# A change to a kernel

A Trainium2 kernel in raw Bass. Each change is traced through the code before it is run; then its result is given, and at the end why.

## The inputs

From the reference program:

~~~python
kernel_name = 'mk_prb_d2_jaxref_r8_9b33fd'
~~~

The reference program's inputs, by name, type and shape:

~~~text
L0_attn_x: float32 [16, 256, 128]
L0_attn_proj_mat: float32 [8, 128]
L0_attn_wq: float32 [128, 128]
L0_attn_bq: float32 [128]
L0_attn_wk: float32 [128, 128]
L0_attn_bk: float32 [128]
L0_attn_wv: float32 [128, 128]
L0_attn_bv: float32 [128]
L0_attn_wo: float32 [128, 128]
L0_attn_bo: float32 [128]
L0_attn_ln1_g: float32 [128]
L0_attn_ln1_b: float32 [128]
L0_attn_w1: float32 [128, 512]
L0_attn_b1: float32 [512]
L0_attn_w2: float32 [512, 128]
L0_attn_b2: float32 [128]
L0_attn_ln2_g: float32 [128]
L0_attn_ln2_b: float32 [128]
L0_ffn_Wqkv: float32 [6, 128, 3072]
L0_ffn_q_scale: float32 [6, 64]
L0_ffn_k_scale: float32 [6, 64]
L0_ffn_Wo: float32 [6, 1024, 128]
L0_ffn_ln_g: float32 [6, 128]
L0_ffn_ln_b: float32 [6, 128]
L0_ffn_W1: float32 [6, 128, 682]
L0_ffn_b1: float32 [6, 682]
L0_ffn_W2: float32 [6, 341, 128]
L0_ffn_b2: float32 [6, 128]
L1_attn_attention_mask: int32 [8, 512]
L1_attn_Wq: float32 [128, 128]
L1_attn_bq: float32 [128]
L1_attn_Wk: float32 [128, 128]
L1_attn_bk: float32 [128]
L1_attn_Wv: float32 [128, 128]
L1_attn_bv: float32 [128]
L1_attn_Wd: float32 [128, 128]
L1_attn_bd: float32 [128]
L1_attn_gamma: float32 [128]
L1_attn_beta: float32 [128]
L1_ffn_W_gate: float32 [128, 8]
L1_ffn_W_in: float32 [8, 128, 512]
L1_ffn_b_in: float32 [8, 512]
L1_ffn_W_out: float32 [8, 512, 128]
L1_ffn_b_out: float32 [8, 128]
~~~

## The kernel

This version passes the check below. Parts that the changes do not touch are left out, as marked.

~~~python
from contextlib import ExitStack
import numpy as np
import concourse.bass as bass
from concourse import mybir
F32 = mybir.dt.float32
F32R = mybir.dt.float32r
BF16 = mybir.dt.bfloat16
I32 = mybir.dt.int32
U32 = mybir.dt.uint32
ALU = mybir.AluOpType
ACT = mybir.ActivationFunctionType
AX = mybir.AxisListType.X
B, N, D = 16, 256, 128
P = 128
DEPTH, HEADS, DH, WIN = 6, 16, 64, 32
# ... lines 16 to 18 left out
HCH = -(-HID // P)
# ... lines 20 to 22 left out
RAWW = QKVW + 4 * DH
# ... lines 24 to 26 left out
O_VEC = O_W2 + HCH * P
V_G, V_B, V_B1, V_B2 = 0, 1, 2, 2 + 2 * HCH
LW = O_VEC + 2 + 2 * HCH + 1
# ... lines 30 to 35 left out
def after(eng, sem, count):
    if not isinstance(count, int) or count > 0:
        eng.wait_ge(sem, count)
# ... lines 39 to 47 left out
def layers_phase(nc, layer_qk, layer_w, consts, XF, RAW, raw_in, x_attn, slots, xs):
    ctx = ExitStack()
    with ctx:
        def sb(name, shape, dt=F32):
            return ctx.enter_context(nc.sbuf_tensor(name, shape, dt))
        def sem(name):
            return ctx.enter_context(nc.semaphore(name))
        W = sb("layer_w", [P, LW])
# ... lines 56 to 72 left out
        IDENT = sb("ident", [P, P])
        IDR = sb("ident_r", [P, P], F32R)
        MEAN = sb("mean_sel", [P, P])
        ZS, ZC, XN = sb("y_shifted", [P, N]), sb("y_centered", [P, N]), sb("y_normed", [P, N])
        DG = sb("rstd_diag", [P, 2, P])
        ZQ = DG
        GG = sb("gate", [P, HCH, N])
        NMX = sb("neg_max", [P, 8], F32R)
        SM, RS = sb("row_sum", [P, 8]), sb("row_rsum", [P, 8])
        NCOL = 66
        ARG, YR, RT = sb("rsqrt_arg", [P, NCOL]), sb("rsqrt_val", [P, NCOL]), sb("rsqrt_tmp", [P, NCOL])
        SS = sb("qk_sumsq", [P, 64])
        TINY = sb("tiny", [P, 2])
        RN = [sb(f"rnorm{i}", [P, NCOL]) for i in range(2)]
# ... lines 87 to 89 left out
        TP, S, A, X = ps("ps_qk_t"), ps("ps_scores"), ps("ps_attention"), ps("ps_tail")
# ... lines 91 to 93 left out
        setup, w_hi, w_lo, cs_built = sem("setup"), sem("qkv_w_hi_done"), sem("qkv_w_lo_done"), sem("cs_built")
# ... lines 95 to 122 left out
        def _(sp):
            sp.dma_start(ROT[:].rearrange("p a b c d -> p (a b c d)"), consts["rotary"]).then_inc(const_in, 16)
            sp.dma_start(MASK[:].rearrange("p a b -> p (a b)"), consts["mask"]).then_inc(const_in, 16)
            sp.dma_start(IDENT[:], consts["ident"]).then_inc(const_in, 16)
            sp.dma_start(W[:, O_WO:O_W1], layer_w[0, :, O_WO:O_W1]).then_inc(wo_in, 16)
            sp.dma_start(W[:, O_W1:LW], layer_w[0, :, O_W1:LW]).then_inc(w_in, 16)
            sp.wait_ge(w_lo, 3)
            sp.wait_ge(cs_built, 1)
            sp.dma_start(RAW[:], layer_qk[1]).then_inc(raw_in, 16)
# ... lines 132 to 162 left out
            def turn(layer, j):
# ... lines 164 to 168 left out
                if j == B and more(layer):
# ... lines 170 to 172 left out
                    sp.dma_start(RAW[:], layer_qk[layer + 2]).then_inc(raw_in, 16)
                    sp.wait_ge(wo_mm, projected)
                    sp.dma_start(W[:, O_WO:O_W1], layer_w[layer + 1, :, O_WO:O_W1]).then_inc(wo_in, 16)
                if j == B + 2 and more(layer):
                    sp.wait_ge(resid2, layer * B + 2 * B)
                    sp.dma_start(W[:, O_W1:LW], layer_w[layer + 1, :, O_W1:LW]).then_inc(w_in, 16)
            turns(sp, lambda: None, turn)
# ... lines 180 to 186 stand in the diff
            mm = nc.tensor.matmul
            def project(m, t, x, bank, done):
                for half in range(2):
                    out, o = bank[:, 512 * half:512 * half + 512], x * INNER + 512 * half
# ... lines 191 to 403 left out
            pe.wait_ge(setup, NSETUP)
# ... lines 405 to 409 left out
        def _(act):
            a = nc.scalar.activation
            def weights_high(layer, x, sem, used):
                o = slice(x * INNER, (x + 1) * INNER)
                act.wait_ge(raw_in, layer * 16 + 16)
                after(act, sem, used)
                a(HI[:, o], RAW[:, o], ACT.Copy).then_inc(w_hi, 1)
            def high_part(m):
                if m.live:
                    after(act, proj_v, m.n * 2 - 2)
                    act.wait_ge(resid2, m.n + 1)
                    a(XHI[m.p][0:64, :], XF[0:64, m.b, :], ACT.Copy).then_inc(x_hi, 1)
                    a(XHI[m.p][64:P, 1:N], XF[64:P, m.b, 0:N - 1], ACT.Copy).then_inc(x_hi, 1)
# ... lines 423 to 427 left out
            def q_t_out(g):
                if g.live:
                    act.wait_ge(tq_mm, g.n + 1)
                    after(act, scores, g.n - 3)
                    a(QT[:, 4 * g.half:4 * g.half + 4, g.t * P:(g.t + 1) * P], TP[:].rearrange("p (c k) -> p c k", k=P),
                      ACT.Copy).then_inc(qt_out, 1)
            def k_t_out(g):
# ... lines 435 to 441 left out
                for h in range(2):
                    r = slice(DH * h, DH * h + DH)
                    a(KD[r, h, 4 * g.half:4 * g.half + 4, base:base + P], TP[r, :].rearrange("p (c k) -> p c k", k=P),
                      ACT.Copy).then_inc(kt_out, 1)
            def mask_in(g):
                if g.live:
# ... lines 448 to 450 left out
                    a(S[:].rearrange("p (c k) -> p c k", k=P), MASK[:, g.t:g.t + 1, :].broadcast_to([P, 4, P]), ACT.Copy).then_inc(masked, 1)
            def exps(g):
                if g.live:
# ... lines 454 to 456 left out
                    a(E[:, g.k % 2, :], S[:], ACT.Exp, scale=8.0).then_inc(exped, 1)
            def probs_t_out(g):
                if g.live:
                    act.wait_ge(pt_mm, g.n + 1)
                    after(act, pv_mm, g.n)
                    a(PT[:], A[:], ACT.Copy).then_inc(pt_out, 1)
            def out_t_out(g):
                if g.live:
                    act.wait_ge(ot_mm, g.n + 1)
                    after(act, wo_half if g.half == 0 else wo_mm, g.m.n)
                    a(OT[:, 4 * g.half:4 * g.half + 4, g.t * P:(g.t + 1) * P], A[:].rearrange("p (c k) -> p c k", k=P),
                      ACT.Copy).then_inc(ot_out, 1)
            def values_out(m, t):
                if m.live:
                    act.wait_ge(proj_v, m.n * 2 + t + 1)
                    after(act, v2_in, m.n * V2DMA - V2DMA + V2TILE0 if t == 0 else m.n * V2DMA)
                    a(VT[:, t].rearrange("p h c e -> p (h c e)"), PJ[0][:], ACT.Copy).then_inc(v_out, 1)
# ... lines 474 to 477 left out
            def scale_bias(m):
                if m.live:
                    act.wait_ge(normed, m.n + 1)
                    a(XN[:], XN[:], ACT.Identity, scale=W[:, O_VEC + V_G:O_VEC + V_G + 1],
                      bias=W[:, O_VEC + V_B:O_VEC + V_B + 1]).then_inc(affine, 1)
            def gate(m, j):
                if m.live:
                    if j == 0:
                        after(act, w2_mm, m.n)
                    act.wait_ge(w1_mm, m.n * HCH + j + 1)
                    a(GG[:, j, :], W1B[j][:, N:2 * N], ACT.Gelu,
                      bias=W[:, O_VEC + V_B1 + HCH + j:O_VEC + V_B1 + HCH + j + 1]).then_inc(gated, 1)
            def first():
                act.sem_inc(resid2, B)
# ... lines 492 to 494 left out
                act.wait_ge(setup, 2)
                a(KD[:].rearrange("p h c k -> p (h c) k"), ZS[:, 0:1].unsqueeze(2).broadcast_to((P, 16, KW)), ACT.Copy).then_inc(prepared, 1)
                act.wait_ge(setup, NSETUP)
# ... lines 498 to 550 left out
        def _(pool):
            tt = nc.gpsimd.tensor_tensor
            def low_part(m, before):
# ... lines 554 to 558 left out
                tt(XLO[m.p][0:64, :], XF[0:64, m.b, :], XHI[m.p][0:64, :].bitcast(F32), ALU.subtract).then_inc(x_lo, 1)
                tt(XLO[m.p][64:P, 1:N], XF[64:P, m.b, 0:N - 1], XHI[m.p][64:P, 1:N].bitcast(F32), ALU.subtract).then_inc(x_lo, 1)
                pool.wait_ge(x_lo, m.n * 2 + 2)
            def weights_low(layer, x):
                o = slice(x * INNER, (x + 1) * INNER)
                pool.wait_ge(w_hi, layer * 3 + x + 1)
                tt(LO[:, o], RAW[:, o], HI[:, o].bitcast(F32), ALU.subtract).then_inc(w_lo, 1)
# ... lines 566 to 570 left out
            def scale(m, k):
# ... lines 572 to 603 left out
        def _(dve):
            tt, stt, ts, cp = nc.vector.tensor_tensor, nc.vector.scalar_tensor_tensor, nc.vector.tensor_scalar, nc.vector.tensor_copy
            nc.vector.memset(MEAN[:], 1.0 / D).then_inc(setup, 1)
            nc.vector.memset(ZS[:], 0.0).then_inc(setup, 1)
            nc.vector.memset(ARG[:], 1.0).then_inc(setup, 1)
# ... lines 609 to 664 left out
            def newton(m, e):
# ... lines 666 to 771 left out
BLK = 512
NBLK = B * N // BLK
RH, RD, RM = 16, 8, 128
ROUND = 12582912.0
TWO_PI = 6.2831850
# ... lines 777 to 780 left out
AW = A_VEC + 12
PAIRS = 16
def features_phase(nc, xT, attn_w, consts, XF, x_attn, qk_first, RAW, raw_in, expert_w, split):
    ctx, signals = ExitStack(), []
    with ctx:
        def sb(name, shape, dt=F32):
            return ctx.enter_context(nc.sbuf_tensor("f_" + name, shape, dt))
        def sem(name):
            signals.append(nc.alloc_semaphore(name="f_" + name))
            return signals[-1]
        W = sb("w", [P, AW])
        PB, PST = sb("proj_blocks", [P, BLK]), sb("proj_stacked", [P, BLK], F32R)
        IDENT, MEAN = sb("ident", [P, P]), sb("mean_sel", [P, P])
# ... lines 794 to 807 left out
        ZC, ZQ, ZCT, ZQT = (sb(x, [P, BLK]) for x in ("centered", "centered_sq", "centered_tail", "centered_sq_tail"))
        DG = sb("rstd_diag", [P, 3, 4, P])
        ARG, YR, RT, RN = (sb(x, [P, 12]) for x in ("rsqrt_arg", "rsqrt_val", "rsqrt_tmp", "rnorm"))
# ... lines 811 to 814 left out
        c_in, x_in, x_out, setup = sem("c_in"), [sem(f"x_in{k}") for k in range(2)], [sem(f"x_out{k}") for k in range(2)], sem("setup")
# ... lines 816 to 889 left out
        def _(pe):
# ... lines 891 to 974 left out
            def tail_wo(q):
                pe.wait_ge(at_out, q + 1)
                after(pe, xo, 2 * q - 1)
                mm(G[:], W[:, A_WO:A_WO + P], AT[:], start=True, stop=True).then_inc(wo_done, 1)
# ... lines 979 to 990 left out
            def tail_hidden(q, k):
# ... lines 992 to 995 left out
                mm(hidden_bank(q, k)[:], W[:, A_W1 + k * P:A_W1 + (k + 1) * P], YN[:], start=True, stop=True).then_inc(h_mm, 1)
# ... lines 997 to 1004 left out
            pe.wait_ge(setup, 3)
# ... lines 1006 to 1013 left out
            pe.wait_ge(setup, NSETUP)
# ... lines 1015 to 1074 left out
        def _(act):
            a = nc.scalar.activation
            def round_pair(U):
                act.wait_ge(angle, U + 1)
                after(act, frac, U - 1)
                a(NR[:, U % 2, :], TB[U % 2][:], ACT.Copy, bias=ROUND).then_inc(rounded_act, 1)
            def sines(U):
# ... lines 1082 to 1084 left out
                a(FT[:, R % 2, 2 * h:2 * h + 2, 1, :], RR[:, U % 2, :].rearrange("p (x k) -> p x k", x=2), ACT.Sin, scale=-TWO_PI).then_inc(feats, 1)
                act.wait_ge(fabs, U + 1)
                a(FT[:, R % 2, 2 * h:2 * h + 2, 0, :], RA[:, U % 2, :].rearrange("p (x k) -> p x k", x=2), ACT.Sin, bias=HALFPI[:],
                  scale=-TWO_PI).then_inc(feats, 1)
# ... lines 1089 to 1091 left out
            def norm_affine(b):
                act.wait_ge(n_out, 2 * b + 1)
                after(act, proj, 3 * b)
                a(X2N[:], X2N[:], ACT.Identity, scale=vec(AV_G1), bias=vec(AV_B1)).then_inc(n_aff, 1)
            def q_out(b):
                act.wait_ge(proj, 3 * b + 2)
                after(act, q_in, STACK * b)
                a(QHI[:], NB[:], ACT.Identity, bias=vec(AV_BQ)).then_inc(kq_hi, 1)
            def k_out(b):
                act.wait_ge(proj, 3 * b + 1)
                after(act, k_in, STACK * b)
                a(KHI[:], NB[:], ACT.Identity, bias=vec(AV_BK)).then_inc(kq_hi, 1)
            def kv_scaled(i, s):
                act.wait_ge(used, 8 * i + 2 * s + 2)
                after(act, kvt, 2 * (i - 1) + s + 1)
                a(KVS[:, s, :], KV[:, 2 * P * s:2 * P * s + 2 * P], ACT.Copy, scale=1.0 / RM).then_inc(kvs_out, 1)
            def kv_out(i, s):
                act.wait_ge(kvt, 2 * i + s + 1)
                after(act, used, 8 * i)
                for r in range(2):
                    o = (2 * s + r) * P
                    a(diag_of(KVP[:, s, r].rearrange("p j k -> p (j k)")), AB[:, o:o + P].rearrange("p (g j d) -> p j g d", g=4, j=4),
                      ACT.Copy).then_inc(kvp_out, 1)
            def attn_out(q):
                act.wait_ge(used, 8 * q + 8)
                after(act, wo_done, q)
                a(AT[:], AB[:], ACT.Copy).then_inc(at_out, 1)
# ... lines 1119 to 1121 left out
            def tail_affine(q):
                act.wait_ge(t_out, q + 1)
                a(YN[:], YN[:], ACT.Identity, scale=vec(AV_G2), bias=vec(AV_B2)).then_inc(t_aff, 1)
            def tail_relu(q, k):
# ... lines 1126 to 1128 left out
                a(H[:, k, :], hidden_bank(q, k)[:], ACT.Relu, bias=vec(AV_BH + k)).then_inc(h_out, 1)
            act.wait_ge(setup, 3)
# ... lines 1131 to 1136 left out
            act.wait_ge(setup, NSETUP)
# ... lines 1138 to 1178 left out
        def _(dve):
            tt, stt, ts, cp = nc.vector.tensor_tensor, nc.vector.scalar_tensor_tensor, nc.vector.tensor_scalar, nc.vector.tensor_copy
            nc.vector.memset(MEAN[:], 1.0 / D).then_inc(setup, 1)
            nc.vector.memset(HALFPI[:], float(np.pi / 2)).then_inc(setup, 1)
            nc.vector.memset(ARG[:], 1.0).then_inc(setup, 1)
            dve.wait_ge(setup, 3)
            def round_pair(U):
                dve.wait_ge(angle, U + 1)
                ts(NR[:, U % 2, :], TB[U % 2][:], ROUND, None, ALU.add).then_inc(rounded_dve, 1)
            def fraction(U):
                dve.wait_ge(rounded_dve if U % 2 else rounded_act, U // 2 + 1)
                after(dve, feats, 2 * U - 2)
                stt(RR[:, U % 2, :], NR[:, U % 2, :], ROUND, TB[U % 2][:], ALU.subtract, ALU.subtract).then_inc(frac, 1)
                dve.wait_ge(frac, U + 1)
                ts(RA[:, U % 2, :].bitcast(I32), RR[:, U % 2, :].bitcast(I32), 0x7FFFFFFF, None, ALU.bitwise_and).then_inc(fabs, 1)
            def norm_center(b):
                dve.wait_ge(n_mean, b + 1)
                tt(ZC[:], X[:, b, :], NB[:], ALU.subtract).then_inc(n_cent, 1)
            def norm_args(b):
                dve.wait_ge(n_var, b + 1)
                v = NB[:, 0:8].rearrange("p (c u) -> p c u", u=2)[:, :, 0]
                ts(ARG[:, 0:4], v, 1.0 / (D * D), 1e-5 / (D * D), ALU.mult, ALU.add).then_inc(n_arg, 1)
                ts(ARG[:, 4:8], v, (1.0 + 1e-5) / (D * D), 1e-10 / (D * D), ALU.mult, ALU.add).then_inc(n_arg, 1)
            def tail_args(q):
                dve.wait_ge(t_var, q + 1)
                ts(ARG[:, 8:12], G[:, 0:8].rearrange("p (c u) -> p c u", u=2)[:, :, 0], 1.0 / (D * D), 1e-5 / (D * D), ALU.mult, ALU.add).then_inc(t_arg, 1)
            def newton(n, b, q):
# ... lines 1206 to 1233 left out
            def norm_out(b, k):
# ... lines 1235 to 1238 left out
                tt(XF2(XF, b) if k == 0 else X2N[:], ZC[:], NB[:], ALU.mult).then_inc(n_out, 1)
            def k_low(b):
                dve.wait_ge(kq_hi, 2 * b + 1)
                after(dve, k_in, STACK * b)
                stt(KLO[:], NB[:], vec(AV_BK), KHI[:].bitcast(F32), ALU.add, ALU.subtract).then_inc(kq_lo, 1)
            def q_low(b):
                dve.wait_ge(kq_hi, 2 * b + 2)
                after(dve, q_in, STACK * b)
                stt(QLO[:], NB[:], vec(AV_BQ), QHI[:].bitcast(F32), ALU.add, ALU.subtract).then_inc(kq_lo, 1)
            def v_out(b):
                dve.wait_ge(proj, 3 * b + 3)
                for c in range(4):
                    tt(diag_of(VP[:, b % 2, c].rearrange("p j g e -> p (j g e)")), NB[:, c * P:(c + 1) * P].rearrange("p (g j d) -> p j g d", g=4, j=4),
                       W[:, A_BV:A_BV + P].rearrange("p (g j d) -> p j g d", g=4, j=4), ALU.add).then_inc(vpad, 1)
            def tail_y(q):
# ... lines 1254 to 1256 left out
                stt(Y[q % 2][:], G[:], vec(AV_BO), XF2(XF, q), ALU.add, ALU.add).then_inc(y_done, 1)
            def tail_center(q):
                dve.wait_ge(t_mean, q + 1)
                dve.wait_ge(y_done, q + 1)
                tt(ZCT[:], Y[q % 2][:], G[:], ALU.subtract).then_inc(t_cent, 1)
# ... lines 1262 to 1277 left out
            ts(PB[:], PB[:], float(1.0 / (np.sqrt(RD) * 2 * np.pi)), None, ALU.mult).then_inc(setup, 1)
            dve.wait_ge(setup, 4)
            cp(PST[:], PB[:]).then_inc(setup, 1)
            dve.wait_ge(setup, 5)
            tt(PST[64:P, :], PB[64:P, :], PST[64:P, :].bitcast(F32), ALU.subtract).then_inc(setup, 1)
            nc.vector.memset(VP[:, 0], 0.0).then_inc(setup, 1)
            nc.vector.memset(VP[:, 1], 0.0).then_inc(setup, 1)
            nc.vector.memset(KVP[:], 0.0).then_inc(setup, 1)
            k_low(0)
            q_low(0)
            dve.wait_ge(setup, NSETUP)
# ... lines 1289 to 1340 left out
def XF2(XF, i):
    return XF[:].rearrange("p (i s) t -> p i (s t)", s=2)[:, i, :]
E_, TOPK, HM = 8, 2, 4
NT = BLK // P
NG = B * N // P
NPOS = TOPK * NG
TILES = (TOPK * B * N + E_ * (BLK - 1)) // BLK
NSLOT = TILES * BLK
ROWW = P + 2
VW = P + 2
# ... lines 1351 to 1354 left out
C_WQ, C_WK, C_WV, C_WD, C_BK, C_BV, C_VEC = 0, 128, 256, 384, 512, 640, 768
CV_BQ, CV_BD, CV_G, CV_B = 0, 1, 2, 3
CW = C_VEC + 4
R_IDENT = CW
R_HEADS = R_IDENT + P
# ... lines 1360 to 1366 stand in the diff
R_TILE = R_STEP + E_
NEWTON = 12
def experts_phase(nc, x_attn, split, expert_b, xs, XF, RAW, out):
    ctx = ExitStack()
    with ctx:
        def sb(name, shape, dt=F32):
            return ctx.enter_context(nc.sbuf_tensor("e_" + name, shape, dt))
# ... lines 1374 to 1385 stand in the diff
        X2, YR, RT = (sb(x, [P, NG]) for x in ("rsqrt_arg", "rsqrt_val", "rsqrt_tmp"))
        V2 = sb("sum_squares", [P, NG])
        STAT = sb("moments", [P, NG, 6])
        MEANS, DIFF, SHIFT = sb("means", [P, NG]), sb("mean_diff", [P, NG]), sb("shift", [P, NG])
        MAXED, BESTID = sb("best", [P, TOPK, NG]), sb("best_id", [P, NG])
        TIED, REST = sb("best_at", [P, NG, E_]), sb("gates_but_best", [P, NG, E_])
        GD, GE, GP = sb("gate_diff", [P, NG]), sb("gate_exp", [P, NG]), sb("gate_sum", [P, NG])
        OH, INC, PW = (sb(x, [P, E_, NPOS]) for x in ("one_hot", "counted", "places_by_expert"))
        CMP, NTI, SCN, START = sb("tile_needed", [P, E_, E_]), sb("tiles", [P, E_]), sb("tiles_to", [P, E_]), sb("first_slot", [P, E_])
        SEL, EIF = sb("experts_past", [P, TILES, E_]), sb("expert_of_tile", [P, TILES])
# ... lines 1396 to 1401 left out
        VE = [sb(f"v_ext{k}", [P, NT, VW]) for k in range(2)]
# ... lines 1403 to 1407 left out
        EB = [sb(f"bias{k}", [P, 8]) for k in range(4)]
# ... lines 1409 to 1411 left out
        HHI, HLO = (sb(f"hidden_{x}", [P, NRING, BLK], F32R) for x in ("hi", "lo"))
        XT += [sb(f"tile_rows{k}", [P, NT, ROWW])[:] for k in (4, 5)] + [VE[k][:] for k in range(2)]
        YS = [sb(f"tile_y{k}", [P, BLK]) for k in range(2)]
# ... lines 1415 to 1432 stand in the diff
        q_mm, k_mm, v_mm, q_min, q_relu, elu, k_min, q_done, k_done, v_out = (sem(x) for x in (
            "q_mm", "k_mm", "v_mm", "q_min", "q_relu", "elu", "k_min", "q_done", "k_done", "v_out"))
        kv_mm, kv_heads, nd_mm, ctx_done, ctx_mm, ctx_out, biased, hs_mm, hs_sq, hs_out = (sem(x) for x in (
            "kv_mm", "kv_heads", "nd_mm", "ctx_done", "ctx_mm", "ctx_out", "biased", "hs_mm", "hs_sq", "hs_out"))
        shifted, bt_mm, base = sem("shifted"), sem("bt_mm"), sem("base")
        xt_in, (wi_in, wo_in) = [sem(f"xt_in{k}") for k in range(NXT - 2)], ([sem(f"{x}{k}") for k in range(NWB)] for x in ("wi_in", "wo_in"))
        xp_mm, x_hi, x_lo, h_mm, h_out, h_hi, h_lo = (sem(x) for x in ("xp_mm", "x_hi", "x_lo", "h_mm", "h_out", "h_hi", "h_lo"))
        y_mm, y_out, yt_mm, yo_out = (sem(x) for x in ("y_mm", "y_out", "yt_mm", "yo_out"))
# ... lines 1441 to 1450 stand in the diff
            return W[:, C_VEC + k:C_VEC + k + 1]
        def tokens(t):
            return t.rearrange("p (c d) -> p c d", c=NT)
        def ring(t, m):
# ... lines 1455 to 1465 stand in the diff
                if t >= NXT:
                    sp.wait_ge(y_saved[t % 2], 16 * NT * ((t - NXT) // 2 + 1))
                if t >= NXT - 2:
# ... lines 1469 to 1471 left out
            def load_weights(t):
                e = sp.value_load(EID[0:1, t:t + 1], min_val=0, max_val=E_ - 1)
# ... lines 1474 to 1495 left out
            for i in range(NBLK):
                sp.wait_ge(summed, i + 1)
                sp.dma_start(out[:, i], tokens(XF2(XF, i))).then_inc(x_out, 16)
            sp.wait_ge(x_out, 16 * NBLK)
        @block.tensor
# ... lines 1501 to 1534 stand in the diff
                mm(RANK[:], ONES[:], INC[:].rearrange("p e k -> p (e k)"), start=False, stop=True).then_inc(rank_mm, 1)
            def project(i):
                x = XN[:, i, :]
                after(pe, q_relu, i)
                after(pe, q_min, i)
                pe.wait_ge(xn_out, NBLK)
                mm(QB[:], W[:, C_WQ:C_WQ + P], x, start=True, stop=True).then_inc(q_mm, 1)
                after(pe, k_min, i)
                for c in range(NT):
                    last = mm(KB[:, chunk(c)], x[:, chunk(c)], W[:, C_WK:C_WK + P], start=True, stop=True)
# ... lines 1545 to 1615 left out
            def hidden(t, m):
# ... lines 1617 to 1627 left out
                mm(HB[m][:], w[:, 0, chunk(m)], XLO[b][:], start=False, stop=True).then_inc(h_mm, 1)
            def output(t, m):
# ... lines 1630 to 1636 left out
                mm(YB[b][:], w[:, 1, chunk(HM + m)], HHI[:, q, :], start=False, stop=(m == HM - 1)).then_inc(y_mm, 1)
            def rows_out(t):
                pe.wait_ge(y_out, t + 1)
                after(pe, yo_out, t)
                for c in range(NT):
                    last = flip(YT[:, chunk(c)], YS[t % 2][:, chunk(c)], IDENT[:])
# ... lines 1643 to 1650 left out
                    if m == 1 and t + 1 < TILES:
                        rows_in(t + 1)
                    if m == 2 and t >= 2:
                        rows_out(t - 2)
# ... lines 1655 to 1670 stand in the diff
                a(XF2(XF, i), XF2(XF, i), ACT.Identity, bias=vec(CV_B)).then_inc(shifted, 1)
            for n in range(NBLK + 2):
                if n < NBLK:
                    act.wait_ge(q_mm, n + 1)
                    act.wait_ge(q_min, n + 1)
                    after(act, nd_mm, n - 1)
                    a(Q[n % 2][:], QB[:], ACT.Relu, bias=vec(CV_BQ)).then_inc(q_relu, 1)
# ... lines 1678 to 1682 left out
                    a(XN[:, n, :], XN[:, n, :], ACT.Identity, bias=vec(CV_BD)).then_inc(biased, 1)
                if n >= 2:
                    act.wait_ge(ctx_mm, n - 1)
                    after(act, hs_mm, n - 2)
                    a(CTX[:], CXT[:], ACT.Copy).then_inc(ctx_out, 1)
# ... lines 1688 to 1692 left out
            def rows_high(t):
                act.wait_ge(xp_mm, t + 1)
                after(act, h_mm, HM * (t - 1))
                a(XHI[t % 2][:], XP[:], ACT.Copy).then_inc(x_hi, 1)
            def hidden_high(t, m):
                act.wait_ge(h_out, HM * t + m + 1)
                after(act, y_mm, HM * t + m - NRING + 1)
                a(HHI[:, ring(t, m), :], H[:, m, :], ACT.Copy).then_inc(h_hi, 1)
            rows_high(0)
            for t in range(TILES):
                for m in range(HM):
                    act.wait_ge(h_mm, HM * t + m + 1)
                    after(act, h_lo, HM * (t - 1) + m + 1)
                    a(H[:, m, :], HB[m][:], ACT.Gelu, bias=EB[t % 4][:, m:m + 1]).then_inc(h_out, 1)
# ... lines 1707 to 1710 left out
                    if m == 2 and t + 1 < TILES:
                        rows_high(t + 1)
            hidden_high(TILES - 1, HM - 1)
        @block.gpsimd
# ... lines 1715 to 1729 stand in the diff
                pool.wait_ge(yo_out, t + 1)
                for c in range(NT):
                    nc.gpsimd.indirect_dma_start(
                        out=yout, out_offset=bass.IndirectOffsetOnAxis(ap=XT[t % NXT][:, c, P:P + 1].bitcast(U32), axis=0),
                        in_=YO[t % 2][:, c, :], in_offset=None).then_inc(y_saved[t % 2], 16)
        @block.vector
        def _(dve):
            tt, stt, ts, cp = nc.vector.tensor_tensor, nc.vector.scalar_tensor_tensor, nc.vector.tensor_scalar, nc.vector.tensor_copy
            k = [0]
            def step(ins):
                ins.then_inc(chain, 1)
                k[0] += 1
            def chained():
                dve.wait_ge(chain, k[0])
# ... lines 1744 to 1765 stand in the diff
            step(tt(V2[:], STAT[:, :, 2], STAT[:, :, 5], ALU.add))
            chained()
            step(ts(MEANS[:], MEANS[:], 0.5, None, ALU.mult))
            step(tt(DIFF[:], DIFF[:], DIFF[:], ALU.mult))
            step(ts(V2[:], V2[:], 1.0 / D, 1e-5, ALU.mult, ALU.add))
            chained()
            def rsqrt(second):
                yi = YR[:].bitcast(I32)
                for j in range(NEWTON):
                    if j > 0 or second:
                        dve.wait_ge(newton, (NEWTON + 1) * second + j)
                    if j == 0 and not second:
                        ins = stt(X2[:], DIFF[:], 0.25, V2[:], ALU.mult, ALU.add)
                    elif j == 0:
                        chained()
                        ins = ts(X2[:], V2[:], 1.0 / D, 1e-12, ALU.mult, ALU.add)
                    elif j == 1:
                        ins = ts(yi, X2[:].bitcast(I32), 1, None, ALU.arith_shift_right)
                    elif j == 2:
                        ins = ts(yi, yi, -1.0, RSQRT_SEED, ALU.mult, ALU.add)
                    elif j % 3 == 0:
                        ins = tt(RT[:], YR[:], YR[:], ALU.mult)
                    elif j % 3 == 1:
                        ins = stt(RT[:], RT[:], -0.5, X2[:], ALU.mult, ALU.mult)
                    else:
                        ins = stt(YR[:], RT[:], 1.5, YR[:], ALU.add, ALU.mult)
                    ins.then_inc(newton, 1)
# ... lines 1793 to 1803 stand in the diff
            dve.wait_ge(gate_mm, NBLK)
            for s, gates in enumerate((GATE, REST[:])):
                chosen = OH[:].rearrange("p e (s g) -> p s g e", s=TOPK)[:, s]
                step(nc.vector.tensor_reduce(MAXED[:, s, :], gates, AX, ALU.max))
                chained()
                step(tt(TIED[:], gates, MAXED[:, s, :].unsqueeze(2).broadcast_to(by_gate), ALU.is_equal))
                chained()
                step(tt(TIED[:], TIED[:], ids, ALU.mult))
                chained()
                step(nc.vector.tensor_reduce(BESTID[:], TIED[:], AX, ALU.min))
                chained()
                ins = tt(chosen, ids, BESTID[:].unsqueeze(2).broadcast_to(by_gate), ALU.is_equal)
                if s == 0:
                    step(ins)
                    chained()
                    step(stt(REST[:], chosen, -3.0e38, gates, ALU.mult, ALU.add))
# ... lines 1820 to 1826 stand in the diff
            step(tt(CMP[:], TOTAL[:, 0:E_].unsqueeze(2).broadcast_to((P, E_, E_)), STEPS[:].unsqueeze(1).broadcast_to((P, E_, E_)), ALU.is_gt))
            chained()
            step(nc.vector.reduce_sum(NTI[:], CMP[:], AX))
            chained()
            step(nc.vector.tensor_tensor_scan(SCN[:], ONES[:, 0:E_], NTI[:], 0.0, ALU.mult, ALU.add))
            chained()
            step(tt(START[:], SCN[:], NTI[:], ALU.subtract))
            chained()
            step(ts(START[:], START[:], float(BLK), None, ALU.mult))
            chained()
            dve.wait_ge(gate_exp, 1)
            step(ts(GP[:], GE[:], 1.0, None, ALU.add))
            chained()
            nc.vector.reciprocal(XR[:, 0, :, P + 1], GP[:]).then_inc(weights, 1)
            dve.wait_ge(weights, 1)
            tt(XR[:, 1, :, P + 1], XR[:, 0, :, P + 1], GE[:], ALU.mult).then_inc(weights, 1)
# ... lines 1843 to 1849 left out
            cp(POSI[:], POSF[:]).then_inc(placed, 1)
            step(tt(SEL[:], SCN[:].unsqueeze(1).broadcast_to((P, TILES, E_)), TILEID[:].unsqueeze(2).broadcast_to((P, TILES, E_)), ALU.is_le))
            chained()
            step(nc.vector.reduce_sum(EIF[:], SEL[:], AX))
            chained()
            ts(EID[:], EIF[:], E_ - 1.0, None, ALU.min).then_inc(expert_ids, 1)
            def qk_in(i):
                dve.wait_ge(q_mm, i + 1)
                after(dve, elu, 2 * i - 1)
                ts(QM[:], QB[:], vec(CV_BQ), 0.0, ALU.add, ALU.min).then_inc(q_min, 1)
                dve.wait_ge(k_mm, i + 1)
                after(dve, k_done, i)
                step(tt(tokens(KR[:]), tokens(KB[:]), row(W[:, C_BK:C_BK + P]), ALU.add))
# ... lines 1863 to 1868 stand in the diff
                dve.wait_ge(kv_mm, i + 1)
                after(dve, nd_mm, i)
                step(ts(KS[:], KV[:, 0:2 * VW].rearrange("p (s w) -> p s w", s=2)[:, :, P], 1e-6, None, ALU.add))
                for s in range(2):
                    step(tt(NUMW[:, s, :], KV[:, s * VW:s * VW + P], HEADMASK[:], ALU.mult))
                chained()
                for s in range(2):
                    step(ts(DENW[:, s, :], HEADMASK[:, 0:P:HD1], KS[:, s:s + 1], None, ALU.mult))
                chained()
                dve.sem_inc(kv_heads, 1)
# ... lines 1879 to 1892 left out
            def stream(i):
                dve.wait_ge(hs_mm, i + 1)
                tt(tokens(XN[:, i, :]), tokens(HS[:]), row(GROW[:]), ALU.mult).then_inc(hs_out, 1)
# ... lines 1896 to 1915 left out
            def rows_low(t):
                dve.wait_ge(x_hi, t + 1)
                after(dve, h_mm, HM * (t - 1))
                tt(XLO[t % 2][:], XP[:], XHI[t % 2][:].bitcast(F32), ALU.subtract).then_inc(x_lo, 1)
            def hidden_low(t, m):
                dve.wait_ge(h_hi, HM * t + m + 1)
                after(dve, y_mm, HM * t + m - NRING + 1)
                tt(HLO[:, ring(t, m), :], H[:, m, :], HHI[:, ring(t, m), :].bitcast(F32), ALU.subtract).then_inc(h_lo, 1)
            def output(t):
                dve.wait_ge(y_mm, HM * (t + 1))
                after(dve, yt_mm, t - 1)
                ts(YS[t % 2][:], YB[t % 2][:], EB[t % 4][:, HM:HM + 1], None, ALU.add).then_inc(y_out, 1)
            def weighed(t):
                dve.wait_ge(yt_mm, t + 1)
                after(dve, y_saved[t % 2], 16 * NT * (t // 2))
                tt(YO[t % 2], tokens(YT[:]), XT[t % NXT][:, :, P + 1:P + 2].broadcast_to((P, NT, P)), ALU.mult).then_inc(yo_out, 1)
# ... lines 1932 to 1944 left out
            for i in range(NBLK):
# ... lines 1946 to 1950 left out
                tt(XF2(XF, i), XF2(XF, i), ZQ[i % 2][:], ALU.add).then_inc(summed, 1)
HD1 = D // HEADS
def constant_tables():
# ... lines 1954 to 1958 left out
    scale = np.tile(np.power(base[None, :], ((t - N // 2) / np.float32(WIN // 2))[:, None]).astype(np.float32), (1, 2))
# ... lines 1960 to 1977 left out
def layers_layout(Wqkv, q_scale, k_scale, Wo, ln_g, ln_b, W1, b1, W2, b2):
# ... lines 1979 to 1986 left out
    for r in range(2):
        o = O_W1 + r * HCH * P
        out[:, :, o:o + HID] = W1[:, :, r * HID:(r + 1) * HID]
        bias = np.zeros((DEPTH, HCH * P), np.float32)
# ... lines 1991 to 2067 left out
def build(nc, aps, out):
    x_attn = nc.dram_tensor("x_attn", (P, NBLK, BLK), F32, kind="Internal").ap()
# ... lines 2070 to 2072 left out
    with nc.sbuf_tensor("stream", [P, B, N], F32) as XF:
        with nc.sbuf_tensor("qkv_w_raw", [P, RAWW], F32) as RAW, nc.semaphore("qkv_raw_in") as raw_in:
# ... lines 2075 to 2077 left out
~~~

## The check

Each version is built for the chip and then run in the instruction-level simulator with its race detector on. The run must end, and the outputs must be finite and agree with the reference within bounds. A version can fail by a data race, a semaphore race, a deadlock, NaN or inf, wrong values, a read of memory that it has not written, or a refusal by the build. The simulator fills memory that was never written with NaN and refuses most reads of bytes that still belong to an earlier tile. The race detector takes semaphore waits and drains, with what follows from them, as order. Queue order serves between TensorE's matmuls and transposes, except in the row-tile case below; on another engine it does not order a compute instruction's write after an earlier compute instruction's read, whatever the distance. It also counts as data races, when nothing orders them, two engines on one PSUM bank and 32-partition quadrant, reads included; two matmuls from different row tiles of one tiling mode into one bank and quadrant; and two Pool instructions in which different Q7 cores both read or both write the same 16 partitions, the cores being counted from each operand's start partition. A wait on an engine's compute instruction covers its earlier compute instructions. Most reads of SBUF or PSUM bytes last written under another tensor's name are refused, padding included.

## Change 1, to the kernel above

~~~diff
--- before.py
+++ after.py
@@ -180,7 +180,7 @@
             sp.wait_ge(v2_in, NTURN * V2DMA)
             sp.wait_ge(rows_empty, 16)
             sp.wait_ge(raw_in, (DEPTH + 1) * 16)
-            sp.dma_start(RAW[:, R_XA:R_XA + BLK], x_attn[:, 0, :]).then_inc(raw_in, 16)
+            sp.dma_start(RAW[:, R_XA:R_XA + 2 * BLK], x_attn[:, 0:2, :].rearrange("p i x -> p (i x)")).then_inc(raw_in, 16)
             sp.wait_ge(raw_in, (DEPTH + 2) * 16)
         @block.tensor
         def _(pe):
@@ -1360,7 +1360,7 @@
 R_WG = R_HEADS + P
 R_IOTA = R_WG + E_
 R_XA = R_IOTA + E_
-R_TRI = R_XA + BLK
+R_TRI = R_XA + 2 * BLK
 R_GROW = R_TRI + P
 R_SEG = R_GROW + P
 R_STEP = R_SEG + E_ * NPOS
@@ -1374,12 +1374,12 @@
         def sem(name):
             return ctx.enter_context(nc.semaphore("e_" + name))
         W = RAW
-        XA0 = RAW[:, R_XA:R_XA + BLK]
+        XA0, XA1 = (RAW[:, o:o + BLK] for o in (R_XA, R_XA + BLK))
         WG, IDENT, HEADMASK, IOTA = (RAW[:, o:o + w] for o, w in ((R_WG, E_), (R_IDENT, P), (R_HEADS, P), (R_IOTA, E_)))
         TRI, GROW, SEG = (RAW[:, o:o + w] for o, w in ((R_TRI, P), (R_GROW, P), (R_SEG, E_ * NPOS)))
         STEPS, TILEID = RAW[:, R_STEP:R_STEP + E_], RAW[:, R_TILE:R_TILE + TILES]
         CENT, ONES = sb("centering", [P, P]), sb("ones", [P, P])
-        WDC = sb("w_d_centered", [P, P])
+        WDC, WGC = sb("w_d_centered", [P, P]), sb("w_gate_centered", [P, E_])
         XN = sb("x_normed", [P, NBLK, BLK])
         XR = sb("rows", [P, TOPK, NG, ROWW])
         ZQ = [sb(f"squares{k}", [P, BLK]) for k in range(2)]
@@ -1415,18 +1415,18 @@
         YO = [Q[k][:].rearrange("p (c d) -> p c d", c=NT) for k in range(2)]
         YL = XR[:].rearrange("p s g d -> p (s g d)")[:, 0:NBLK * TOPK * BLK].rearrange("p (i c s d) -> p i c s d", i=NBLK, c=NT, s=TOPK)
         BK = [ctx.enter_context(nc.psum_tensor(f"e_ps_{k}", [P, BLK], F32)) for k in range(8)]
-        GATE, FOLD = BK[0][:, 0:NG * E_].rearrange("p (g e) -> p g e", e=E_), BK[7]
+        GATE, FOLD = BK[7][:, 0:NG * E_].rearrange("p (g e) -> p g e", e=E_), BK[7][:, NG * E_:]
         RANK, TOTAL = BK[0], BK[1]
         QB, KB, VB, KV, NUM, DEN, CXT, HS = BK[3], BK[4], BK[5], BK[6], BK[7], BK[2], BK[0], BK[1]
         BT = BK[3:5]
         HB, YB, XP, YT = (BK[0], BK[1], BK[6], BK[7]), BK[2:4], BK[4], BK[5]
         yout = nc.dram_tensor("expert_y", (TOPK * B * N + NSLOT, P), F32, kind="Internal").ap()
         ytok = yout[0:TOPK * B * N, :].rearrange("(p r) d -> p (r d)", p=P)
-        xa_in = [sem(f"xa_in{k}") for k in range(2)]
-        setup, fold_mm = sem("setup"), sem("fold_mm")
-        x1_dve, x1_pool, newton = sem("x1_dve"), sem("x1_pool"), sem("newton")
-        x1t_mm, rows_dve, rows_act, rows1, back_mm, xn_out, gate_mm = (sem(x) for x in (
-            "x1t_mm", "rows_dve", "rows_act", "rows1", "back_mm", "xn_out", "gate_mm"))
+        xa_in = [sem(f"xa_in{k}") for k in range(3)]
+        setup, folded, filled, fold_mm = sem("setup"), sem("folded"), sem("filled"), sem("fold_mm")
+        x1_done, measured, newton = sem("x1_done"), sem("measured"), sem("newton")
+        x1t_mm, raw_out, rows0, rows1, back_mm, xn_out, gate_mm = (sem(x) for x in (
+            "x1t_mm", "raw_out", "rows0", "rows1", "back_mm", "xn_out", "gate_mm"))
         chain, gate_diff, gate_exp, counted, rank_mm, placed, expert_ids, payload, weights = (sem(x) for x in (
             "chain", "gate_diff", "gate_exp", "counted", "rank_mm", "placed", "expert_ids", "payload", "weights"))
         scattered = sem("scattered")
@@ -1441,10 +1441,8 @@
         y_saved, y_in = [sem(f"y_saved{k}") for k in range(2)], [sem(f"y_in{k}") for k in range(4)]
         summed, x_out = sem("summed"), sem("x_out")
         block = ctx.enter_context(nc.Block())
-        SETUP = 5
-        ON_ACT = (4, 5, 6)
-        def rows_made(eng, i):
-            eng.wait_ge(rows_act if i in ON_ACT else rows_dve, len([j for j in range(i + 1) if (j in ON_ACT) == (i in ON_ACT)]))
+        def bank_of(i):
+            return BK[i % (NBLK - 1)]
         def chunk(c):
             return slice(c * P, (c + 1) * P)
         def vec(k):
@@ -1455,11 +1453,11 @@
             return (HM * t + m) % NRING
         @block.sync
         def _(sp):
-            sp.dma_start(XN[:, 1:4, :], x_attn[:, 1:4, :]).then_inc(xa_in[0], 16)
-            sp.dma_start(XN[:, 4:NBLK, :], x_attn[:, 4:NBLK, :]).then_inc(xa_in[1], 16)
+            for k in range(3):
+                sp.dma_start(XN[:, 2 * k + 2:2 * k + 4, :], x_attn[:, 2 * k + 2:2 * k + 4, :]).then_inc(xa_in[k], 16)
             for i in range(NBLK):
                 g = slice(NT * i, NT * i + NT)
-                rows_made(sp, i)
+                sp.wait_ge(rows0, i + 1)
                 sp.dma_start(XR[:, 1, g, 0:P], XR[:, 0, g, 0:P]).then_inc(rows1, 16)
             sp.wait_ge(expert_ids, 1)
             def load_rows(t):
@@ -1501,34 +1499,32 @@
         def _(pe):
             mm, flip = nc.tensor.matmul, nc.tensor.transpose
             pe.wait_ge(setup, 1)
-            mm(FOLD[:, 0:P], W[:, C_WD:C_WD + P], CENT[:], start=True, stop=True).then_inc(fold_mm, 1)
+            mm(FOLD[:, 0:P], W[:, C_WD:C_WD + P], CENT[:], start=True, stop=True)
+            mm(FOLD[:, P:P + E_], CENT[:], WG[:], start=True, stop=True).then_inc(fold_mm, 1)
             for i in range(NBLK):
-                if i < NBLK // 2:
-                    pe.wait_ge(x1_dve, i + 1)
-                else:
-                    pe.wait_ge(x1_pool, i + 1 - NBLK // 2)
+                pe.wait_ge(x1_done, i + 1)
                 if i == NBLK - 1:
-                    pe.wait_ge(setup, SETUP)
+                    pe.wait_ge(raw_out, 1)
                 for c in range(NT):
-                    last = flip(BK[i][:, chunk(c)], XF2(XF, i)[:, chunk(c)], IDENT[:])
+                    last = flip(bank_of(i)[:, chunk(c)], XF2(XF, i)[:, chunk(c)], IDENT[:])
                 last.then_inc(x1t_mm, 1)
+                if i == 0:
+                    pe.wait_ge(folded, 2)
+                for c in range(NT):
+                    last = mm(GATE[:, NT * i + c, :], XF2(XF, i)[:, chunk(c)], WGC[:], start=True, stop=True)
+                last.then_inc(gate_mm, 1)
             def to_features(i):
-                rows_made(pe, i)
+                pe.wait_ge(rows0, i + 1)
+                if i == 0:
+                    pe.wait_ge(xn_out, 1)
                 for c in range(NT):
-                    last = flip(BK[i][:, chunk(c)], XR[:, 0, NT * i + c, 0:P], IDENT[:])
+                    last = flip(bank_of(max(i, 1))[:, chunk(c)], XR[:, 0, NT * i + c, 0:P], IDENT[:])
                 last.then_inc(back_mm, 1)
-            def gate(i):
-                pe.wait_ge(xn_out, i + 1)
-                for c in range(NT):
-                    last = mm(GATE[:, NT * i + c, :], XN[:, i, chunk(c)], WG[:], start=True, stop=True)
-                last.then_inc(gate_mm, 1)
-            for n in range(NBLK + 2):
-                if n < NBLK:
-                    to_features(n)
-                if n >= 2:
-                    gate(n - 2)
+            for i in [*range(1, NBLK), 0]:
+                to_features(i)
             def ranks():
                 pe.wait_ge(counted, 1)
+                pe.wait_ge(filled, 1)
                 mm(RANK[:], TRI[:], OH[:].rearrange("p e k -> p (e k)"), start=True, stop=False)
                 pe.wait_ge(counted, 2)
                 mm(TOTAL[:, 0:E_], ONES[:], INC[:, :, NPOS - 1], start=True, stop=True).then_inc(rank_mm, 1)
@@ -1655,16 +1651,25 @@
         @block.scalar
         def _(act):
             a = nc.scalar.activation
+            act.wait_ge(fold_mm, 1)
+            a(WDC[:], FOLD[:, 0:P], ACT.Copy).then_inc(folded, 1)
+            a(WGC[:], FOLD[:, P:P + E_], ACT.Copy).then_inc(folded, 1)
+            act.wait_ge(measured, 1)
+            a(XR[:, 0, 0:NT, 0:P], tokens(BK[0][:]), ACT.Copy).then_inc(raw_out, 1)
             act.wait_ge(newton, NEWTON + 1)
-            for i in ON_ACT:
+            act.wait_ge(raw_out, 1)
+            def features_out(i):
+                act.wait_ge(back_mm, i if i > 0 else NBLK)
+                a(XN[:, i, :], bank_of(max(i, 1))[:], ACT.Copy).then_inc(xn_out, 1)
+            for i in range(NBLK):
                 for c in range(NT * i, NT * i + NT):
-                    last = a(XR[:, 0, c, 0:P], BK[i][:, chunk(c % NT)], ACT.Identity, bias=SHIFT[:, c:c + 1], scale=YR[:, c:c + 1])
-                last.then_inc(rows_act, 1)
-                act.wait_ge(back_mm, i - 3)
-                a(XN[:, i - 4, :], BK[i - 4][:], ACT.Copy).then_inc(xn_out, 1)
-            for i in range(len(ON_ACT), NBLK):
-                act.wait_ge(back_mm, i + 1)
-                a(XN[:, i, :], BK[i][:], ACT.Copy).then_inc(xn_out, 1)
+                    src = bank_of(i)[:, chunk(c % NT)] if i > 0 else XR[:, 0, c, 0:P]
+                    last = a(XR[:, 0, c, 0:P], src, ACT.Identity, bias=SHIFT[:, c:c + 1], scale=YR[:, c:c + 1])
+                last.then_inc(rows0, 1)
+                if i >= 2:
+                    features_out(i - 1)
+            features_out(NBLK - 1)
+            features_out(0)
             act.wait_ge(gate_diff, 1)
             a(GE[:], GD[:], ACT.Exp).then_inc(gate_exp, 1)
             def shift_stream(i):
@@ -1715,15 +1720,20 @@
         def _(pool):
             pos = XR[:].rearrange("p s g d -> p g s d")[:, :, :, P].bitcast(I32)
             nc.gpsimd.iota(pos, [[TOPK, NG], [1, TOPK]], base=0, channel_multiplier=NPOS).then_inc(payload, 1)
-            pool.wait_ge(xa_in[1], 16)
-            for i in range(NBLK // 2, NBLK):
-                nc.gpsimd.tensor_tensor(XF2(XF, i), XN[:, i, :], XF2(XF, i), ALU.add).then_inc(x1_pool, 1)
-            pool.wait_ge(payload, 1)
+            for b in range(2):
+                nc.gpsimd.memset(VE[b][:], 0.0).then_inc(payload, 1)
+            nc.gpsimd.memset(ONES[:], 1.0).then_inc(filled, 1)
+            pool.wait_ge(payload, 3)
+            for b in range(2):
+                nc.gpsimd.memset(VE[b][:, :, P:P + 1], 1.0).then_inc(filled, 1)
             pool.wait_ge(weights, 2)
-            pool.wait_ge(rows1, 16 * NBLK)
             pool.wait_ge(placed, 1)
             for k in range(NPOS):
                 s, g = k // NG, k % NG
+                if s == 0 and g % NT == 0:
+                    pool.wait_ge(rows0, g // NT + 1)
+                if k == NG:
+                    pool.wait_ge(rows1, 16 * NBLK)
                 nc.gpsimd.indirect_dma_start(out=xs, out_offset=bass.IndirectOffsetOnAxis(ap=POSI[:, k:k + 1], axis=0),
                                              in_=XR[:, s, g, :], in_offset=None).then_inc(scattered, 16)
             for t in range(TILES):
@@ -1744,22 +1754,22 @@
             def row(r):
                 return r.unsqueeze(1).broadcast_to((P, NT, P))
             ts(CENT[:], IDENT[:], -1.0 / D, None, ALU.add).then_inc(setup, 1)
-            tt(XF2(XF, 0), XA0, XF2(XF, 0), ALU.add).then_inc(x1_dve, 1)
-            nc.vector.memset(ONES[:], 1.0).then_inc(setup, 1)
-            for b in range(2):
-                step(nc.vector.memset(VE[b][:], 0.0))
-            chained()
-            for b in range(2):
-                nc.vector.memset(VE[b][:, :, P:P + 1], 1.0).then_inc(setup, 1)
-            dve.wait_ge(fold_mm, 1)
-            cp(WDC[:], FOLD[:, 0:P]).then_inc(setup, 1)
-            dve.wait_ge(xa_in[0], 16)
-            for i in range(1, NBLK // 2):
-                tt(XF2(XF, i), XN[:, i, :], XF2(XF, i), ALU.add).then_inc(x1_dve, 1)
-            for i in range(NBLK):
+            for i, xa in enumerate((XA0, XA1)):
+                tt(XF2(XF, i), xa, XF2(XF, i), ALU.add).then_inc(x1_done, 1)
+            def measure(i):
                 dve.wait_ge(x1t_mm, i + 1)
                 for c in range(NT):
-                    step(nc.vector.bn_stats(out=STAT[:, NT * i + c, :], in_=BK[i][:, chunk(c)]))
+                    step(nc.vector.bn_stats(out=STAT[:, NT * i + c, :], in_=bank_of(i)[:, chunk(c)]))
+            measure(0)
+            chained()
+            dve.sem_inc(measured, 1)
+            measure(1)
+            for i in range(2, NBLK):
+                if i % 2 == 0:
+                    dve.wait_ge(xa_in[i // 2 - 1], 16)
+                tt(XF2(XF, i), XN[:, i, :], XF2(XF, i), ALU.add).then_inc(x1_done, 1)
+            for i in range(2, NBLK):
+                measure(i)
             chained()
             step(tt(MEANS[:], STAT[:, :, 1], STAT[:, :, 4], ALU.add))
             step(tt(DIFF[:], STAT[:, :, 1], STAT[:, :, 4], ALU.subtract))
@@ -1793,11 +1803,6 @@
                 dve.wait_ge(newton, (NEWTON + 1) * second + NEWTON)
             rsqrt(0)
             stt(SHIFT[:], MEANS[:], -1.0, YR[:], ALU.mult, ALU.mult).then_inc(newton, 1)
-            for i in range(NBLK):
-                if i not in ON_ACT:
-                    for c in range(NT * i, NT * i + NT):
-                        last = ts(XR[:, 0, c, 0:P], BK[i][:, chunk(c % NT)], MEANS[:, c:c + 1], YR[:, c:c + 1], ALU.subtract, ALU.mult)
-                    last.then_inc(rows_dve, 1)
             by_gate, by_place = (P, NG, E_), (P, E_, NPOS)
             ids = IOTA[:].unsqueeze(1).broadcast_to(by_gate)
             flat = "p e k -> p (e k)"
@@ -1820,7 +1825,9 @@
                     chained()
                 else:
                     ins.then_inc(counted, 1)
-            tt(GD[:], MAXED[:, 1, :], MAXED[:, 0, :], ALU.subtract).then_inc(gate_diff, 1)
+            step(tt(GD[:], MAXED[:, 1, :], MAXED[:, 0, :], ALU.subtract))
+            chained()
+            tt(GD[:], GD[:], YR[:], ALU.mult).then_inc(gate_diff, 1)
             dve.wait_ge(counted, 1)
             nc.vector.tensor_tensor_scan(INC[:].rearrange(flat), SEG[:], OH[:].rearrange(flat), 0.0, ALU.mult, ALU.add).then_inc(counted, 1)
             dve.wait_ge(rank_mm, 1)
@@ -1863,6 +1870,7 @@
                 chained()
                 ts(KM[:], KR[:], 0.0, None, ALU.min).then_inc(k_min, 1)
                 dve.wait_ge(v_mm, i + 1)
+                dve.wait_ge(filled, 3)
                 after(dve, kv_mm, i - 1)
                 tt(VE[i % 2][:, :, 0:P], tokens(VB[:]), row(W[:, C_BV:C_BV + P]), ALU.add).then_inc(v_out, 1)
             def heads(i):
~~~

### Trace

1. Hunks in order.
- The layers `sp` loads two x_attn blocks into RAW at R_XA, and R_TRI onward moves up by 512.
- XA1 and WGC appear. GATE goes to BK[7] columns 0:256, FOLD to the rest.
- New semaphores: `folded`, `filled`, `x1_done`, `measured`, `raw_out`, `rows0`, and a third `xa_in`.
- `bank_of(i)=BK[i % 7]`. XN loads come in three pairs, and the rows1 copies wait on `rows0`.
- PE computes a centred gate weight, runs gate matmuls on XF2, and turns rows back in order 1..7, 0.
- ACT takes WDC, WGC, the raw rows of block 0, all normalised rows and all features.
- Pool fills VE and ONES, drops its adds, and scatters by pieces.
- DVE does all adds, `measure`, and a GD scaling, and waits on `filled`.

2. Do the RAW offsets fit? NBLK=8, NG=32, NPOS=64, TILES=(8192+4088)//512=23. C_VEC+4 gives CW=772, R_HEADS=900, R_WG=1028, R_IOTA=1036, R_XA=1044, R_TRI=2068, R_GROW=2196, R_SEG=2324, R_STEP=2836, R_TILE=2844, end 2867. `weights_high` uses three slices of INNER, and `project` uses two 512-column halves, so INNER=1024 and RAWW is at least 3072+. The table fits. Source `x_attn[:, 0:2, :]` and destination are both [128,1024]. The code that packs the constants for RAW is left out; the names are module constants. The wait `(DEPTH + 2) * 16` closes the load.

3. The FOLD path. DVE writes CENT (`setup` 1) and PE waits for it. `mm(FOLD[:, 0:P]...)` writes BK[7] columns 256:384, the second 384:392. Each starts its own group and neither accumulates, so clearing the bank's bits does no harm: the Trainium skill's PSUM page says first_mm clears bits, not data. ACT reads after `fold_mm` 1. Could PE write GATE into BK[7] while ACT reads FOLD? At i=0 `pe.wait_ge(folded, 2)` precedes the first gate matmul. That also orders WDC and WGC for PE.

4. Blocks through PE and DVE, first trips. DVE adds blocks 0 and 1 from XA0 and XA1, so `x1_done` is 2. PE i=0 transposes into BK[0], `x1t_mm` 1, then the gate. DVE `measure(0)` reads BK[0]; `chained()` then `dve.sem_inc(measured, 1)`. ACT waits `measured`, then copies BK[0] to XR block 0, so two readers of the bank do not overlap. Middle trip i=4: DVE waits `xa_in[1]` for XN 4:6, adds, `x1_done` 5; PE writes BK[4]. Last trip i=7: bank_of(7)=BK[0], and `pe.wait_ge(raw_out, 1)` puts the overwrite after both reads. XN blocks 0 and 1 are not read by any add.

5. Is there a cycle? PE at i=0 needs ACT's `folded`, which needs only `fold_mm`. PE at i=7 needs `raw_out`, which needs `measure(0)`, placed before the later adds on DVE. DVE `measure(1)` needs PE i=1, which needs `x1_done` 2, already given. No cycle arises here.

6. ACT rows and features. `newton` 13 comes after SHIFT and thus after every `measure`. For i=0 the source is XR itself, written by the raw copy and closed by `act.wait_ge(raw_out, 1)`; each instruction works in place. At i=2 ACT has given `rows0` 3 and enters `features_out(1)`, waiting `back_mm` 1. PE `to_features(1)` needs `rows0` 2 and writes BK[1], which ACT has finished reading for rows. At the end, `to_features(7)` writes BK[0] after `rows0` 8. `to_features(0)` writes BK[1] after `xn_out` 1, which is `features_out(1)`, the last reader of BK[1]. `features_out(0)` waits `back_mm` 8. Counts match the order 1..7, 0.

7. XN overwritten by features: ACT writes XN[:, i] after `newton` 13, hence after all DVE adds that read it. XF2 altered by `shift_stream`: the gate matmuls now read XF2. ACT has waited `gate_diff`, which follows DVE's `gate_mm` 8. Ordered.

8. Gate arithmetic. CENT is I−1/D and symmetric, so WGC is the centred WG and x·WGC is the old logit divided by rstd. rstd is positive, so the top two stay the same up to rounding. GD is then multiplied by YR, [128,32] against [128,32], after a `chained()`. The second rsqrt has not overwritten YR there: it comes later in DVE's queue, behind `dve.wait_ge(gate_exp, 1)`, and ACT's Exp waits `gate_diff` 1. Near ties could round otherwise; nothing makes that probable.

9. Banks reused by `ranks`. RANK is BK[0] and TOTAL is BK[1], and ACT reads both in `features_out(7)` and `features_out(0)`. Previously gate matmuls waited for every `xn_out`; now `counted` depends on `gate_mm`, not on ACT's `xn_out`. Does anything hold `ranks()` back? Its own waits, `counted` 1, `filled` 1 and `counted` 2, do not. `project` carries `pe.wait_ge(xn_out, NBLK)`, and a call of `project` before `ranks()` on PE closes it. The call sites lie in omitted lines, so the printed text neither proves nor refutes a race. `ranks` being a function, with `project` needing nothing from the routing for block 0, fits a call after `project(0)`.

10. NUM also sits in BK[7] beside GATE. `ranks` waits `counted`, after DVE's last GATE read; DVE's q and k work comes later in its queue too. QB through KV come after `xn_out` 8.

11. Pool fills. iota and two memsets bring `payload` to 3, and the wait for 3 covers the zero fills before the ones columns. `filled` 1 is ONES and 3 is the second column; one engine increments them. ONES readers: PE waits `filled` 1, and DVE's scan over `ONES[:, 0:E_]` follows `rank_mm`. DVE's VE write waits `filled` 3, and PE reads VE after `v_out`. All operands are SBUF, legal for GpSimd; start partitions agree, so cores coincide.

12. Scatter: k=0 needs `rows0` 1, k=28 needs 8, k=32 needs `rows1` 128. The columns P and P+1 are covered by `payload` 3 and `weights` 2. The removed `rows_dve`, `rows_act` and SETUP have no surviving printed use.

13. Space: WGC adds 32 bytes a partition plus any padding, and semaphores grow by about three. The growth is small.

14. Weighing: every printed access has an ordering. The riskiest new access is `ranks` writing BK[0] and BK[1] against ACT's last feature copies; `pe.wait_ge(xn_out, NBLK)` in `project` closes it if that runs first. The forecast is a pass, with a PSUM race as the main alternative.

Verdict before the run: it passes the check (chance of passing: 73 in 100).

### Result

The version passed the check. It also gave the right result on a Trainium2 chip.

## Why change 1 passed

A near version failed with a data race:

~~~text
PsumBankConflict: PSUM bank conflict (core 0): Activation READ(e_ps_0) and the earlier PE WRITE(e_ps_0) both use PSUM bank 0, partitions 0-31, and nothing orders them: the earlier instruction is PE instruction #25923 and engine Activation is only synchronized with PE instructions through #25919.
Prior Instruction I-29088 :  PE Matmult out=[dt.float32@e_ps_0_set+384:[[512, 128], [1, 128]]] in=[dt.float32@qkv_w_raw_set+772:[[3328, 128], [1, 128]], dt.float32@e_rows_set+390:[[8320, 128], [1, 128]]] start_tensor_calc=True stop_tensor_calc=True is_transpose=True tile_size=(128, 128) tile_position=(0, 0)  update:S[e_back_mm]++1
[cut]
~~~

From that version to this one:

~~~diff
--- before.py
+++ after.py
@@ -1517,7 +1517,7 @@
                 pe.wait_ge(rows0, i + 1)
                 if i == 0:
-                    pe.wait_ge(rows0, NBLK)
+                    pe.wait_ge(xn_out, 1)
                 for c in range(NT):
-                    last = flip(bank_of(i)[:, chunk(c)], XR[:, 0, NT * i + c, 0:P], IDENT[:])
+                    last = flip(bank_of(max(i, 1))[:, chunk(c)], XR[:, 0, NT * i + c, 0:P], IDENT[:])
                 last.then_inc(back_mm, 1)
             for i in [*range(1, NBLK), 0]:
@@ -1661,5 +1661,5 @@
             def features_out(i):
                 act.wait_ge(back_mm, i if i > 0 else NBLK)
-                a(XN[:, i, :], bank_of(i)[:], ACT.Copy).then_inc(xn_out, 1)
+                a(XN[:, i, :], bank_of(max(i, 1))[:], ACT.Copy).then_inc(xn_out, 1)
             for i in range(NBLK):
                 for c in range(NT * i, NT * i + NT):
~~~

Eight blocks share seven banks, because `bank_of(i)` returns `BK[i % (NBLK - 1)]`: block 7 and block 0 both map to bank 0. PE turns rows back in the order 1 to 7, then 0. In the near version block 0's transposes followed block 7's into bank 0, behind only `pe.wait_ge(rows0, NBLK)`. PE had already waited for that value in `to_features(7)`, and it says nothing about ACT's later read of block 7's features.

The message names this. PE #25923 writes `e_ps_0` from offset 390 of the rows, which is 3 × 130, chunk 3 of block 0. ACT is synchronised only through #25919. Four transposes a block make that block 7's last one, so the reader is likely `features_out(7)`, waiting for `back_mm` 7.

Here `bank_of(max(i, 1))` sends block 0 to bank 1, in both the write and the read. `pe.wait_ge(xn_out, 1)` asks that `features_out(1)`, the first feature copy and the last earlier reader of bank 1, is done; the wait for `rows0` 8 in `to_features(7)` already covers it, since ACT issues that copy earlier. `features_out(0)` then waits for `back_mm` 8. The rule that nothing may leave two engines unordered on one bank and quadrant comes from the check and the message. The Trainium skill's PSUM page says the chip raises an error on such an overlap. The near version on a chip: not run.

The trace in hindsight. The forecast was right. Step 6 decided it: block 0 goes to BK[1] "after `xn_out` 1", with the copies in the order 1 to 7, 0. At least one claim goes beyond the printed lines, though the run does not refute it: step 14's "every printed access has an ordering". Step 9 had found that the waits of `ranks`, `counted` 1, `filled` 1 and `counted` 2, do not cover ACT's last copies from BK[0] and BK[1], so the printed lines leave that pair open. Step 9 guessed that `project` runs first, and step 10 placed the q and k work without its call sites. The pass shows that the race detector found these accesses ordered, but not by which line. The near version's race lay at block 0's transpose, which step 14 did not rank as the riskiest.

To carry over. When a change makes two blocks share a PSUM bank and reorders the blocks, check that the second write waits for the last read of the first by the other engine; a wait for an instruction which that engine issues before that read, such as `rows0` 8 before `features_out(7)`, does not cover it.
